# Two-layer network: ternary FFN, state-space scans and mixture of experts

A Trainium2 kernel in raw Bass, and a series of changes to it. Each change is traced through the code, then its result is given.

The four compute engines run the same loop over `BATCH` = 8 elements, each a `front` on the buffers of `FR` followed by a `back` on those of `BK`; the sync engine loads `xin` and stores `xo`. A setup phase first quantizes and folds the weights and is closed by `dve_setup`, `pe_setup`, `act_setup` and `pool_const`. In the loop PE fills PSUM, ScalarE applies activations, the vector engine does norms, scans and residual adds, and GPSIMD does `rstd`, `pre_add` and the products for `dbu`. The buffers are fixed in SBUF and PSUM, and semaphores alone order the engines: a `Signal` counts `per` increments for each element, so `at(i, n)` names the n-th event of element i, and a `Chain` does the same for steps within one engine.

## The inputs

The reference program's inputs, by name, type and shape:

~~~text
L0_attn_x: float32 [8, 512, 128]
L0_attn_W_in: float32 [128, 304]
L0_attn_b_in: float32 [304]
L0_attn_A_log: float32 [16]
L0_attn_W_out: float32 [128, 128]
L0_attn_b_out: float32 [128]
L0_ffn_ln1_g: float32 [128]
L0_ffn_ln1_b: float32 [128]
L0_ffn_w1: float32 [512, 128]
L0_ffn_b1: float32 [512]
L0_ffn_ln2_g: float32 [512]
L0_ffn_ln2_b: float32 [512]
L0_ffn_w2: float32 [128, 512]
L0_ffn_b2: float32 [128]
L1_attn_W_in: float32 [512, 128]
L1_attn_b_in: float32 [512]
L1_attn_conv_w: float32 [256, 1, 3]
L1_attn_conv_b: float32 [256]
L1_attn_W_x: float32 [96, 256]
L1_attn_W_dt: float32 [256, 64]
L1_attn_b_dt: float32 [256]
L1_attn_A_log: float32 [256, 16]
L1_attn_W_out: float32 [128, 256]
L1_attn_b_out: float32 [128]
L1_ffn_W_enc: float32 [128, 256]
L1_ffn_b_enc: float32 [256]
L1_ffn_W_s2c: float32 [256, 64]
L1_ffn_b_s2c: float32 [64]
L1_ffn_Wr: float32 [64, 8]
L1_ffn_br: float32 [8]
L1_ffn_W1: float32 [8, 64, 128]
L1_ffn_b1: float32 [8, 128]
L1_ffn_W2: float32 [8, 128, 64]
L1_ffn_b2: float32 [8, 64]
L1_ffn_W_c2s: float32 [64, 256]
L1_ffn_b_c2s: float32 [256]
L1_ffn_W_dec: float32 [256, 128]
L1_ffn_b_dec: float32 [128]
L1_ffn_ln_g: float32 [128]
L1_ffn_ln_b: float32 [128]
~~~

## The kernel

This version passes the check below. Parts that the changes do not touch are left out, as marked.

~~~python
import numpy as np
import concourse.bass as bass
from concourse import mybir
from contextlib import ExitStack
BATCH, SEQ, D = 8, 512, 128
P = 128
TILES = SEQ // P
HIDDEN = 512
HC = HIDDEN // P
STATES = 16
ENC = 256
EC = ENC // P
MOE = 64
EXPERTS = 8
EH = 128
INNER = 256
IC = INNER // P
RANK = 64
CHUNK = 32
TAPS = 3
EPS = 1e-5
F32 = mybir.dt.float32
BF16 = mybir.dt.bfloat16
ALU = mybir.AluOpType
ACT = mybir.ActivationFunctionType
AX = mybir.AxisListType.X
class Signal:
    def __init__(self, sem, per):
        self.sem, self.per = sem, per
    def at(self, i, n):
        return i * self.per + n
class Chain:
    def __init__(self, eng, sem, per, i):
        self.eng, self.sem, self.per, self.i, self.n = eng, sem, per, i, 0
    def add(self, ins):
        ins.then_inc(self.sem, 1)
        self.n += 1
    def wait(self):
        self.eng.wait_ge(self.sem, self.i * self.per + self.n)
def build(nc, A, out):
    ctx = ExitStack()
    with ctx:
        def sb(name, shape, dt=F32):
            return ctx.enter_context(nc.sbuf_tensor(name, shape, dt))
        def pb(name, shape, dt=F32):
            return ctx.enter_context(nc.psum_tensor(name, shape, dt))
        def sem(name):
            return ctx.enter_context(nc.semaphore(name))
# ... lines 49 to 91 left out
        pool_const = sem("pool_const")
        dve_setup = sem("dve_setup")
        act_setup = sem("act_setup")
        pe_setup = sem("pe_setup")
        class Thread:
            def __init__(self, n, lns, moes, ffns, updates, wide):
                self.n = n
                self.he = wide
                self.x = sb(n + "x", [P, TILES, D])
                self.xp = sb(n + "xp", [P, TILES, D])
                self.st = sb(n + "st", [P, TILES, 6])
                self.mv = sb(n + "mv", [P, TILES, 2])
                self.vv = sb(n + "vv", [P, TILES])
                self.rs = sb(n + "rs", [P, TILES])
                self.z = sb(n + "z", [P, TILES, D])
                self.zT = sb(n + "zT", [P, SEQ])
                self.ps = [pb(f"{n}ps{k}", [P, 512]) for k in range(2)]
                self.po = [pb(f"{n}po{k}", [P, 512]) for k in range(2)]
                norms = lns + moes + ffns
                self.var = Signal(sem(n + "var"), norms)
                self.rstd = Signal(sem(n + "rstd"), norms)
                self.xpre = Signal(sem(n + "xpre"), lns)
                self.x_new = Signal(sem(n + "x_new"), updates)
                self.zn = Signal(sem(n + "zn"), lns * TILES)
                self.zt_ps = Signal(sem(n + "zt_ps"), lns)
                self.zt = Signal(sem(n + "zt"), lns)
                self.s1 = sb(n + "s1", [P, EC, SEQ])
                self.cont = sb(n + "cont", [MOE + 1, SEQ])
                self.lg = sb(n + "lg", [P, TILES, EXPERTS])
                self.mx = sb(n + "mx", [P, TILES])
                self.ex = sb(n + "ex", [P, TILES, EXPERTS])
                self.cmp = sb(n + "cmp", [P, TILES, EXPERTS, EXPERTS])
                self.eq = sb(n + "eq", [P, TILES, EXPERTS, EXPERTS])
                self.rk = sb(n + "rk", [P, TILES, EXPERTS])
                self.sm = sb(n + "sm", [P, TILES])
                self.eo = sb(n + "eo", [P, TILES, MOE + EXPERTS])
                self.gy = sb(n + "gy", [P, EXPERTS, MOE])
                self.eoT = sb(n + "eoT", [MOE + EXPERTS, SEQ])
                self.dd = sb(n + "dd", [P, TILES, D])
                self.enc_ps = Signal(sem(n + "enc_ps"), moes * EC)
                self.s1r = Signal(sem(n + "s1r"), moes * EC)
                self.cont_ps = Signal(sem(n + "cont_ps"), moes)
                self.contr = Signal(sem(n + "contr"), moes)
                self.route_ps = Signal(sem(n + "route_ps"), moes)
                self.lgr = Signal(sem(n + "lgr"), moes)
                self.exr = Signal(sem(n + "exr"), moes)
                self.he_ps = Signal(sem(n + "he_ps"), moes * EXPERTS)
                self.her = Signal(sem(n + "her"), moes * EXPERTS)
                self.ye_ps = Signal(sem(n + "ye_ps"), moes * TILES)
                self.yer = Signal(sem(n + "yer"), moes * TILES)
                self.eor = Signal(sem(n + "eor"), moes)
                self.eoT_ps = Signal(sem(n + "eoT_ps"), moes)
                self.eoTr = Signal(sem(n + "eoTr"), moes)
                self.c2s_ps = Signal(sem(n + "c2s_ps"), moes * EC)
                self.s2r = Signal(sem(n + "s2r"), moes * EC)
                self.dec_ps = Signal(sem(n + "dec_ps"), moes)
                self.ddn = Signal(sem(n + "ddn"), moes)
                self.ddg = Signal(sem(n + "ddg"), moes)
        fwide = sb("fwide", [P, EXPERTS, SEQ])
        bwide = sb("bwide", [P, EXPERTS, SEQ])
        FR = Thread("f_", 4, 1, 2, 3, fwide)
        BK = Thread("b_", 2, 1, 0, 2, bwide)
        w1q, tmp, tmp2 = FR.s1[:, 0, :], BK.s1[:, 0, :], BK.s1[:, 1, :]
        w2q = FR.s1[:, 1, :].rearrange("p (c d) -> p c d", c=HC)
        xin = sb("xin", [P, TILES, D])
        hT = fwide[:, 0:HC, :]
# ... lines 158 to 173 left out
        az_ps = Signal(sem("az_ps"), 1)
        as_ps = Signal(sem("as_ps"), 1)
        bcd_r = Signal(sem("bcd_r"), 1)
        gz_r = Signal(sem("gz_r"), 1)
# ... lines 178 to 188 left out
        dlt = sb("dlt", [RANK, SEQ])
        bc = sb("bc", [96, 3, SEQ])
        bch = sb("bch", [96, 2, SEQ], BF16)
        bc3 = sb("bc3", [96, SEQ], BF16)
        dab = sb("dab", [P, IC, SEQ])
        dex = sb("dex", [P, IC, SEQ])
        cth = dex
        delta = sb("delta", [P, IC, SEQ])
        du = cv[:, 1, :, :]
        dA = sb("dA", [P, 2, IC * SEQ])
        bbc = sb("bbc", [P, 2, SEQ])
        dbu = sb("dbu", [P, 2, IC * SEQ])
        hs = bwide[:, 0:4, :].rearrange("p (b c) t -> p b (c t)", b=2)
        hc = bwide[:, 4:8, :].rearrange("p (b c) t -> p b (c t)", b=2)
        yg = u2
        xo = sb("xo", [P, TILES, D])
        handed = Signal(sem("handed"), 1)
        min_ps = Signal(sem("min_ps"), 2 * IC)
        min_r = Signal(sem("min_r"), 2 * IC)
        rth_r = Signal(sem("rth_r"), 1)
        cv_r = Signal(sem("cv_r"), 1)
        cth_r = Signal(sem("cth_r"), 1)
        u2_r = Signal(sem("u2_r"), 1)
        mx_ps = Signal(sem("mx_ps"), 1)
        dlt_r = Signal(sem("dlt_r"), 1)
        bcf_r = Signal(sem("bcf_r"), 1)
        bc3_r = Signal(sem("bc3_r"), 3)
        mdt_ps = Signal(sem("mdt_ps"), IC)
        mrelu_r = Signal(sem("mrelu_r"), IC)
        mabs_r = Signal(sem("mabs_r"), IC)
        mln_r = Signal(sem("mln_r"), 1)
        delta_r = Signal(sem("delta_r"), 1)
        du_r = Signal(sem("du_r"), 1)
        dA_r = Signal(sem("dA_r"), STATES)
        bbc_ps = Signal(sem("bbc_ps"), STATES)
        bbc_r = Signal(sem("bbc_r"), STATES)
        cbc_ps = Signal(sem("cbc_ps"), STATES)
        dbu_r = Signal(sem("dbu_r"), STATES)
        hs_r = Signal(sem("hs_r"), STATES)
        hc_r = Signal(sem("hc_r"), STATES)
        sum_ps = Signal(sem("sum_ps"), STATES)
        yg_r = Signal(sem("yg_r"), 1)
        mo_ps = Signal(sem("mo_ps"), 1)
        xo_free = Signal(sem("xo_free"), 16)
        dve_f, dve_b = sem("dve_f"), sem("dve_b")
        act_f, act_b = sem("act_f"), sem("act_b")
        block = ctx.enter_context(nc.Block())
        row = lambda ap: ap.rearrange("(a n) -> a n", a=1)
        col = lambda ap: ap.rearrange("(p a) -> p a", a=1)
        tiles = lambda ap: ap.rearrange("(q p) d -> p q d", p=P)
        NLOADS = [0]
        @block.sync
        def _(sp):
            def load(dst, src):
                sp.dma_start(dst, src).then_inc(loads, 16)
                NLOADS[0] += 1
            load(w1[:, :], A["w1T"])
            load(tmp2[:, :], A["w2T"])
            load(columns[:, :], A["columns"])
            load(ln1g[:, :], col(A["L0_ffn_ln1_g"]))
            load(ln1b[:, :], col(A["L0_ffn_ln1_b"]))
            load(bias2[:, :], row(A["L0_ffn_b2"]).broadcast_to([P, D]))
            load(aw_z[:, :], A["L0_attn_W_in"][:, D:2 * D])
            load(ab_z[:, :], col(A["L0_attn_b_in"][D:2 * D]))
            load(aw_o[:, :], A["L0_attn_W_out"])
            load(ab_o[:, :], row(A["L0_attn_b_out"]).broadcast_to([P, D]))
            load(w_enc[:, :], A["L1_ffn_W_enc"])
            load(w_s2c[:, :, :], A["L1_ffn_W_s2c"].rearrange("(c p) m -> p c m", p=P))
            load(b_s2c[:, :], col(A["L1_ffn_b_s2c"]))
            load(w_r[0:MOE, :], A["L1_ffn_Wr"])
            load(w_r[MOE:MOE + 1, :], row(A["L1_ffn_br"]))
            load(w_e1[0:MOE, :, :], A["L1_ffn_W1"].rearrange("e m h -> m e h"))
            load(w_e1[MOE:MOE + 1, :, :], A["L1_ffn_b1"].rearrange("(a e) h -> a e h", a=1))
            load(w_e2[:, :, :], A["L1_ffn_W2"].rearrange("e h m -> h e m"))
            load(b_e2[:, :], A["moe_b2T"])
            load(w_c2s[0:MOE, :], A["L1_ffn_W_c2s"])
            load(w_dec[:, :, :], A["L1_ffn_W_dec"].rearrange("(c p) d -> p c d", p=P))
            load(b_dec[:, :], row(A["L1_ffn_b_dec"]).broadcast_to([P, D]))
            load(mlng[:, :], row(A["L1_ffn_ln_g"]).broadcast_to([P, D]))
            load(mlnb[:, :], row(A["L1_ffn_ln_b"]).broadcast_to([P, D]))
            load(mw_in[:, :], A["mamba_W_inT"])
            load(m_cw[:, :, :], A["L1_attn_conv_w"].rearrange("(c p) a k -> p c (a k)", p=P))
            load(mw_x[:, :, :], A["mamba_W_xT"].rearrange("(c p) m -> p c m", p=P))
            load(mw_dt[:, :], A["mamba_W_dtT"])
            load(mA[:, :, :], A["L1_attn_A_log"].rearrange("(c p) n -> p c n", p=P))
            load(mw_o[:, :, :], A["mamba_W_outT"].rearrange("(c p) d -> p c d", p=P))
            load(mb_o[:, :], row(A["L1_attn_b_out"]).broadcast_to([P, D]))
            sp.wait_ge(pool_const, 1)
            for k in range(3):
                at, of = 32 * k, 2 * D + STATES * k
                load(aw_s[:, at:at + STATES], A["L0_attn_W_in"][:, of:of + STATES])
                load(ab_s[at:at + STATES, :], col(A["L0_attn_b_in"][of:of + STATES]))
            load(aA[64:64 + STATES, :], col(A["L0_attn_A_log"]))
            assert NLOADS[0] == N_LOADS
            sp.dma_start(xin[:, :, :], tiles(A["L0_attn_x"][0, :, :])).then_inc(x_in.sem, 16)
            with sp.Fori(1, BATCH) as i:
                sp.wait_ge(FR.x_new.sem, FR.x_new.at(i - 1, 1))
                sp.dma_start(xin[:, :, :], tiles(A["L0_attn_x"][i, :, :])).then_inc(x_in.sem, 16)
                sp.wait_ge(BK.x_new.sem, BK.x_new.at(i, 0))
                sp.dma_start(tiles(out[i - 1, :, :]), xo[:, :, :]).then_inc(xo_free.sem, 16)
            sp.wait_ge(BK.x_new.sem, BK.x_new.at(BATCH, 0))
            sp.dma_start(tiles(out[BATCH - 1, :, :]), xo[:, :, :]).then_inc(xo_free.sem, 16)
            sp.wait_ge(xo_free.sem, 16 * BATCH)
        @block.gpsimd
        def _(pool):
            n = [0]
            def step(ins):
                ins.then_inc(iota_done, 1)
                n[0] += 1
                pool.wait_ge(iota_done, n[0])
            step(pool.memset(ab_s[:, :], 0.0))
            step(pool.memset(aA[:, :], 0.0))
            pool.memset(aw_s[:, :], 0.0).then_inc(pool_const, 1)
            pool.wait_ge(pool_const, 1)
            step(pool.memset(ones[:, :], 1.0))
            step(pool.memset(mean512[:, :], 1.0 / HIDDEN))
            step(pool.memset(neg_half[:, :], -0.5))
            step(pool.memset(xc[:, :, 0:TAPS - 1], 0.0))
            step(pool.memset(FR.cont[MOE:MOE + 1, :], 1.0))
            step(pool.memset(BK.cont[MOE:MOE + 1, :], 1.0))
            for k in range(2):
                starts = dA[:, k, :].rearrange("p (c t) -> p c t", t=CHUNK)[:, :, 0:1]
                step(pool.memset(starts, 0.0))
            step(pool.memset(ident[:, :], 0.0))
            step(pool.affine_select(out=ident[:, :], in_=ident[:, :], compare_op=ALU.not_equal, fill=1.0,
                                    base=0, pattern=[[-1, P]], channel_multiplier=1))
            step(pool.memset(earlier[:, :, :], 0.0))
            step(pool.affine_select(out=earlier[:, :, :], in_=earlier[:, :, :], compare_op=ALU.is_ge, fill=1.0,
                                    base=0, pattern=[[-1, EXPERTS], [1, EXPERTS]], channel_multiplier=0))
            step(pool.memset(sel[:, :, :], 0.0))
            for piece in range(3):
                step(pool.affine_select(out=sel[:, :, :], in_=sel[:, :, :], compare_op=ALU.not_equal, fill=1.0,
                                        base=-32 * piece, pattern=[[-1, 2 * STATES], [0, P]],
                                        channel_multiplier=1))
            pool.memset(w2[:, :, P:P + 2], 1.0 / HIDDEN).then_inc(pool_const, 1)
            pool.wait_ge(dve_setup, 2)
            def rstd(T, i, k, src, dst):
                pool.wait_ge(T.var.sem, T.var.at(i, k + 1))
                pool.tensor_tensor(out=dst, in0=src, in1=neg_half[:, :], op=ALU.pow).then_inc(T.rstd.sem, 1)
            def pre_add(T, i, l, x, bias, after):
                after()
                b = bias[:, :].rearrange("p (a d) -> p a d", a=1).broadcast_to([P, TILES, D])
                pool.tensor_tensor(out=T.xp[:, :, :], in0=x[:, :, :], in1=b,
                                   op=ALU.add).then_inc(T.xpre.sem, 1)
            def front(i):
                T = FR
                pre_add(T, i, 0, xin, bias2, lambda: (pool.wait_ge(x_in.sem, x_in.at(i, 16)),
                                                      pool.wait_ge(T.x_new.sem, T.x_new.at(i, 0))))
                rstd(T, i, 0, T.vv[:, :], T.rs[:, :])
                rstd(T, i, 1, fvar[:, :], frs[:, :])
                pre_add(T, i, 1, T.x, ab_o, lambda: pool.wait_ge(T.x_new.sem, T.x_new.at(i, 1)))
                rstd(T, i, 2, T.vv[:, :], T.rs[:, :])
                pre_add(T, i, 2, T.x, bias2, lambda: pool.wait_ge(T.x_new.sem, T.x_new.at(i, 2)))
                rstd(T, i, 3, T.vv[:, :], T.rs[:, :])
                rstd(T, i, 4, fvar[:, :], frs[:, :])
                pre_add(T, i, 3, T.x, mlnb, lambda: pool.wait_ge(T.x_new.sem, T.x_new.at(i, 3)))
                rstd(T, i, 5, T.vv[:, :], T.rs[:, :])
                moe(T, i, 6)
            def moe(T, i, k):
                rstd(T, i, k, T.vv[:, :], T.rs[:, :])
                pool.wait_ge(T.ddn.sem, T.ddn.at(i, 1))
                g = mlng[:, :].rearrange("p (a d) -> p a d", a=1).broadcast_to([P, TILES, D])
                pool.tensor_tensor(out=T.dd[:, :, :], in0=T.dd[:, :, :], in1=g,
                                   op=ALU.mult).then_inc(T.ddg.sem, 1)
            def back(i):
                T = BK
                pre_add(T, i, 0, T.x, mb_o, lambda: (pool.wait_ge(handed.sem, handed.at(i, 1)),
                                                     pool.wait_ge(T.x_new.sem, T.x_new.at(i, 0))))
                rstd(T, i, 0, T.vv[:, :], T.rs[:, :])
                pool.wait_ge(du_r.sem, du_r.at(i, 1))
                for n_ in range(STATES):
                    b = n_ % 2
                    pool.wait_ge(bbc_r.sem, bbc_r.at(i, n_ + 1))
                    pool.wait_ge(hs_r.sem, hs_r.at(i, max(n_ - 1, 0)))
                    in1 = bbc[:, b, :].rearrange("p (a t) -> p a t", a=1).broadcast_to([P, IC, SEQ])
                    pool.tensor_tensor(out=dbu[:, b, :].rearrange("p (c t) -> p c t", c=IC),
                                       in0=du[:, :, :], in1=in1, op=ALU.mult).then_inc(dbu_r.sem, 1)
                pre_add(T, i, 1, T.x, mlnb, lambda: pool.wait_ge(T.x_new.sem, T.x_new.at(i, 1)))
                rstd(T, i, 1, T.vv[:, :], T.rs[:, :])
                moe(T, i, 2)
            with pool.Fori(0, BATCH) as i:
                front(i)
                back(i)
        @block.vector
        def _(dve):
            n = [0]
            def step(ins):
                ins.then_inc(dve_f, 1)
                n[0] += 1
                dve.wait_ge(dve_f, n[0])
            dve.wait_ge(loads, 16 * N_LOADS)
            dve.wait_ge(pool_const, 2)
            w2v = tmp2[:, :]
            dve.wait_ge(pe_setup, 2)
            for k, w in enumerate((w1[:, :], w2v)):
                q = qs[:, 4 * k:4 * k + 4]
                step(dve.tensor_scalar(out=q[:, 0:1], in0=FR.ps[k][:, 0:1], scalar1=1.0 / (D * HIDDEN),
                                       scalar2=1e-5, op0=ALU.mult, op1=ALU.max))
                step(dve.reciprocal(out=q[:, 1:2], in_=q[:, 0:1]))
                step(dve.tensor_scalar(out=tmp[:, :], in0=w, scalar1=q[:, 1:2], scalar2=-0.5,
                                       op0=ALU.mult, op1=ALU.is_lt))
                step(dve.tensor_scalar(out=w, in0=w, scalar1=q[:, 1:2], scalar2=0.5,
                                       op0=ALU.mult, op1=ALU.is_gt))
                step(dve.tensor_tensor(out=w, in0=w, in1=tmp[:, :], op=ALU.subtract))
                dst = w1q[:, :] if k == 0 else w2q[:, :, :].rearrange("p c d -> p (c d)")
                step(dve.tensor_scalar(out=dst, in0=w, scalar1=q[:, 0:1], scalar2=None, op0=ALU.mult))
            step(dve.tensor_scalar(out=w1[:, :], in0=w1q[:, :], scalar1=ln1g[:, 0:1], scalar2=None, op0=ALU.mult))
            for c in range(HC):
                step(dve.tensor_scalar(out=w2[:, c, 0:P], in0=w2q[:, c, :], scalar1=ln2g[:, c:c + 1],
                                       scalar2=None, op0=ALU.mult))
                step(dve.tensor_scalar(out=tmp[:, c * P:(c + 1) * P], in0=w2q[:, c, :],
                                       scalar1=ln2b[:, c:c + 1], scalar2=None, op0=ALU.mult))
            for a in (b_enc[:, :], w_s2c[:, :, :], b_c2s[:, :], w_dec[:, :, :], mlng[:, :], mlnb[:, :],
                      mw_x[:, :, :]):
                step(dve.tensor_scalar(out=a, in0=a, scalar1=0.5, scalar2=None, op0=ALU.mult))
            step(dve.tensor_scalar(out=mw_o[:, :, :], in0=mw_o[:, :, :], scalar1=0.25, scalar2=None, op0=ALU.mult))
            dve.wait_ge(act_setup, 4)
            step(dve.tensor_scalar(out=mA[:, :, :], in0=mA[:, :, :], scalar1=-1.0, scalar2=None, op0=ALU.mult))
            step(dve.tensor_scalar(out=aA[:, :], in0=aA[:, :], scalar1=-1.0, scalar2=None, op0=ALU.mult))
            dve.memset(qs[:, 3:4], 0.0).then_inc(dve_setup, 1)
            dve.wait_ge(pe_setup, 3)
            for c in range(HC):
                step(dve.tensor_tensor(out=w2[:, c, 0:P], in0=w2[:, c, 0:P], in1=FR.po[0][:, 0:P],
                                       op=ALU.subtract))
            step(dve.tensor_tensor(out=bias2[:, :], in0=bias2[:, :], in1=FR.po[0][:, P:2 * P], op=ALU.add))
            step(dve.tensor_scalar(out=bias2[:, :], in0=bias2[:, :], scalar1=0.5, scalar2=None, op0=ALU.mult))
            step(dve.tensor_tensor(out=b1[:, :], in0=b1[:, :], in1=FR.po[0][:, 2 * P:2 * P + HC], op=ALU.add))
            step(dve.tensor_tensor(out=b_dec[:, :], in0=b_dec[:, :], in1=FR.po[1][:, 0:P], op=ALU.add))
            step(dve.tensor_tensor(out=b_s2c[:, :], in0=b_s2c[:, :], in1=FR.po[1][0:MOE, P:P + 1], op=ALU.add))
            step(dve.tensor_copy(out=w_c2s[MOE:MOE + EXPERTS, :], in_=FR.ps[1][0:EXPERTS, 0:ENC]))
            dve.memset(qs[:, 3:4], 0.0).then_inc(dve_setup, 1)
            SET = n[0]
            def norm(T, ch, i, l, k, x, double, sig=None):
                for q in range(TILES):
                    ch.add(dve.bn_stats(out=T.st[:, q, :], in_=x[:, q, :]))
                ch.wait()
                dve.memset(T.vv[:, 0:1], 0.0)
                for q in range(TILES):
                    ch.add(dve.bn_aggr(out=T.mv[:, q, :], in_=T.st[:, q, :]))
                ch.wait()
                s1, s2 = (1.0 + EPS, EPS * EPS) if double else (1.0, EPS)
                dve.tensor_scalar(out=T.vv[:, :], in0=T.mv[:, :, 1], scalar1=s1, scalar2=s2,
                                  op0=ALU.mult, op1=ALU.add).then_inc(T.var.sem, 1)
                dve.wait_ge(T.rstd.sem, T.rstd.at(i, k + 1))
                for q in range(TILES):
                    ins = dve.tensor_scalar(out=(T.z if sig is None else T.dd)[:, q, :], in0=x[:, q, :],
                                            scalar1=T.mv[:, q, 0:1], scalar2=T.rs[:, q:q + 1],
                                            op0=ALU.subtract, op1=ALU.mult)
                    if sig is None:
                        ins.then_inc(T.zn.sem, 1)
                    elif q < TILES - 1:
                        ch.add(ins)
                    else:
                        ins.then_inc(sig.sem, 1)
            def ffn(ch, i, f, l, k, x, x_ready):
                T = FR
# ... lines 445 to 464 left out
                dve.tensor_scalar(out=fvar[:, :], in0=fvar[:, :], scalar1=EPS, scalar2=None,
                                  op0=ALU.max).then_inc(T.var.sem, 1)
                dve.wait_ge(T.rstd.sem, T.rstd.at(i, k + 2))
                ch.add(dve.tensor_scalar(out=frs[:, :], in0=frs[:, :], scalar1=0.5, scalar2=None, op0=ALU.mult))
                ch.wait()
                dve.wait_ge(T.xpre.sem, T.xpre.at(i, l + 1))
                for q in range(TILES):
# ... lines 472 to 476 left out
                    else:
                        ins.then_inc(T.x_new.sem, 1)
            def attn(ch, i):
                T = FR
                dve.wait_ge(T.x_new.sem, T.x_new.at(i, 1))
                norm(T, ch, i, 1, 2, T.x, False)
                R = slice(64, 64 + STATES)
                dve.wait_ge(bcd_r.sem, bcd_r.at(i, 1))
                dve.wait_ge(aln_r.sem, aln_r.at(i, 1))
                dve.scalar_tensor_tensor(out=adt[R, 2, :], in0=bcd[R, :], scalar=0.0, in1=adt[R, 1, :],
                                         op0=ALU.max, op1=ALU.add).then_inc(adelta_r.sem, 1)
                dve.wait_ge(adA_r.sem, adA_r.at(i, 1))
                ch.add(dve.tensor_tensor_scan(out=ah[32:32 + STATES, :], data0=adA[:, :], data1=bcd[0:STATES, :],
# ... lines 490 to 497 left out
                for q in range(TILES):
# ... lines 499 to 503 left out
                    else:
                        ins.then_inc(T.x_new.sem, 1)
            def moe(T, ch, i, l, k, dst, dst_sem, free):
                dve.wait_ge(T.x_new.sem, T.x_new.at(i, l))
                norm(T, ch, i, l, k, T.x, False)
                dve.wait_ge(T.cont_ps.sem, T.cont_ps.at(i, 1))
# ... lines 510 to 573 left out
            def front(i):
                ch = Chain(dve, dve_f, DVE_F, i)
                ch.n = SET
                T = FR
                def first():
                    dve.wait_ge(x_in.sem, x_in.at(i, 16))
                ffn(ch, i, 0, 0, 0, xin, first)
                attn(ch, i)
                ffn(ch, i, 1, 2, 3, T.x, lambda: dve.wait_ge(T.x_new.sem, T.x_new.at(i, 2)))
                def free():
                    dve.wait_ge(BK.x_new.sem, BK.x_new.at(i, 0))
                moe(T, ch, i, 3, 5, BK.x, handed, free)
                assert ch.n - SET == DVE_F, ch.n - SET
            def back(i):
                ch = Chain(dve, dve_b, DVE_B, i)
                T = BK
# ... lines 590 to 616 left out
                R = slice(64, 96)
# ... lines 618 to 627 left out
                for c in range(IC):
                    dve.wait_ge(mabs_r.sem, mabs_r.at(i, c + 1))
                    dve.tensor_scalar(out=delta[:, c, :], in0=T.ps[c][:, :], scalar1=mb_dt[:, c:c + 1],
                                      scalar2=0.0, op0=ALU.add, op1=ALU.max).then_inc(mrelu_r.sem, 1)
                dve.wait_ge(mln_r.sem, mln_r.at(i, 1))
                dve.wait_ge(mrelu_r.sem, mrelu_r.at(i, IC))
# ... lines 634 to 638 left out
                def read_out(n_):
                    b = n_ % 2
                    dve.wait_ge(cbc_ps.sem, cbc_ps.at(i, n_ + 1))
                    dve.wait_ge(hs_r.sem, hs_r.at(i, n_ + 1))
                    if n_ >= 2:
                        dve.wait_ge(sum_ps.sem, sum_ps.at(i, n_ - 1))
# ... lines 645 to 648 left out
                for n_ in range(STATES):
# ... lines 650 to 654 left out
                    dve.tensor_tensor_scan(out=hs[:, b, :], data0=dA[:, b, :], data1=dbu[:, b, :],
                                           initial=0.0, op0=ALU.mult, op1=ALU.add).then_inc(hs_r.sem, 1)
                    if n_ >= 1:
                        read_out(n_ - 1)
# ... lines 659 to 668 left out
                dve.tensor_tensor(out=T.x[:, :, :], in0=T.ps[0][:, :].rearrange("p (q d) -> p q d", q=TILES),
                                  in1=T.xp[:, :, :], op=ALU.add).then_inc(T.x_new.sem, 1)
                def free():
                    dve.wait_ge(xo_free.sem, xo_free.at(i, 0))
                moe(T, ch, i, 1, 1, xo, T.x_new, free)
                assert ch.n == DVE_B, ch.n
            with dve.Fori(0, BATCH) as i:
                front(i)
                back(i)
        @block.scalar
        def _(act):
            act.wait_ge(loads, 16 * N_LOADS)
            act.activation(out=tmp[:, :], in_=w1[:, :], func=ACT.Abs, accum_out=qs[:, 2:3]).then_inc(act_setup, 1)
            act.wait_ge(act_setup, 1)
            act.activation(out=tmp[:, :], in_=tmp2[:, :], func=ACT.Abs, accum_out=qs[:, 6:7]).then_inc(act_setup, 1)
            act.preload_act_table_set("natural_log_exp_and_others")
            act.activation(out=mA[:, :, :], in_=mA[:, :, :], func=ACT.Exp).then_inc(act_setup, 1)
            act.activation(out=aA[:, :], in_=aA[:, :], func=ACT.Exp).then_inc(act_setup, 1)
            act.wait_ge(dve_setup, 2)
            def zt(T, i, l):
                act.wait_ge(T.zt_ps.sem, T.zt_ps.at(i, l + 1))
                act.activation(out=T.zT[:, :], in_=T.ps[0][:, :], func=ACT.Copy).then_inc(T.zt.sem, 1)
            def ffn(i, f, l):
                act.preload_act_table(ACT.Gelu)
                zt(FR, i, l)
                for c in range(HC):
                    act.wait_ge(h_ps.sem, h_ps.at(i, f * HC + c + 1))
                    act.activation(out=hT[:, c, :], in_=FR.ps[(c + 1) % 2][:, :], func=ACT.Gelu,
                                   bias=b1[:, c:c + 1]).then_inc(h_r.sem, 1)
            def attn(i):
                T = FR
                R = slice(64, 64 + STATES)
                zt(T, i, 1)
                act.wait_ge(az_ps.sem, az_ps.at(i, 1))
                act.activation(out=gz[:, :], in_=T.ps[1][:, :], func=ACT.Gelu, bias=ab_z[:, :]).then_inc(gz_r.sem, 1)
                act.preload_act_table_set("natural_log_exp_and_others")
                act.wait_ge(as_ps.sem, as_ps.at(i, 1))
                act.activation(out=bcd[:, :], in_=T.ps[0][0:96, :], func=ACT.Identity,
                               bias=ab_s[:, :]).then_inc(bcd_r.sem, 1)
                ch = Chain(act, act_f, ACT_F, i)
                act.wait_ge(bcd_r.sem, bcd_r.at(i, 1))
                ch.add(act.activation(out=adt[R, 0, :], in_=bcd[R, :], func=ACT.Abs))
                ch.wait()
                ch.add(act.activation(out=adt[R, 0, :], in_=adt[R, 0, :], func=ACT.Exp, scale=-1.0))
                ch.wait()
                act.activation(out=adt[R, 1, :], in_=adt[R, 0, :], func=ACT.Ln, bias=1.0).then_inc(aln_r.sem, 1)
                act.wait_ge(adelta_r.sem, adelta_r.at(i, 1))
                act.activation(out=adA[:, :], in_=adt[R, 2, :], func=ACT.Exp,
                               scale=aA[R, :]).then_inc(adA_r.sem, 1)
                assert ch.n == ACT_F
            def moe(T, i, l):
                act.preload_act_table(ACT.Exp)
                zt(T, i, l)
                for c in range(EC):
                    act.wait_ge(T.enc_ps.sem, T.enc_ps.at(i, c + 1))
                    act.activation(out=T.s1[:, c, :], in_=T.ps[(c + 1) % 2][:, :], func=ACT.Tanh,
                                   bias=b_enc[:, c:c + 1], scale=0.5).then_inc(T.s1r.sem, 1)
                for e in range(EXPERTS):
                    act.wait_ge(T.he_ps.sem, T.he_ps.at(i, e + 1))
                    act.activation(out=T.he[:, e, :], in_=T.ps[(e + 1) % 2][:, :],
                                   func=ACT.Relu).then_inc(T.her.sem, 1)
                    if e == 3:
                        act.wait_ge(T.lgr.sem, T.lgr.at(i, 1))
                        act.activation(out=T.ex[:, :, :], in_=T.lg[:, :, :], func=ACT.Exp).then_inc(T.exr.sem, 1)
                act.wait_ge(T.eoT_ps.sem, T.eoT_ps.at(i, 1))
                act.activation(out=T.eoT[:, :], in_=T.ps[0][0:MOE + EXPERTS, :],
                               func=ACT.Copy).then_inc(T.eoTr.sem, 1)
                for c in range(EC):
                    act.wait_ge(T.c2s_ps.sem, T.c2s_ps.at(i, c + 1))
                    act.activation(out=T.s1[:, c, :], in_=T.ps[(c + 1) % 2][:, :], func=ACT.Tanh,
                                   bias=b_c2s[:, c:c + 1], scale=0.5).then_inc(T.s2r.sem, 1)
            def front(i):
                ffn(i, 0, 0)
                attn(i)
                ffn(i, 1, 2)
                moe(FR, i, 3)
            def back(i):
                T = BK
                zt(T, i, 0)
                for c in range(2 * IC):
                    act.wait_ge(min_ps.sem, min_ps.at(i, c + 1))
# ... lines 750 to 770 left out
                for n_ in range(STATES):
# ... lines 772 to 776 left out
                    if n_ >= 2:
                        act.wait_ge(hs_r.sem, hs_r.at(i, n_ - 1))
                    for c in range(IC):
                        dst = dA[:, b, c * SEQ:(c + 1) * SEQ].rearrange("p (k t) -> p k t", t=CHUNK)[:, :, 1:]
# ... lines 781 to 787 left out
                moe(T, i, 1)
            with act.Fori(0, BATCH) as i:
                front(i)
                back(i)
        @block.tensor
        def _(pe):
            pe.wait_ge(pool_const, 2)
            for k in range(2):
                pe.wait_ge(act_setup, k + 1)
                pe.matmul(FR.ps[k][:, 0:1], lhsT=ones[:, :], rhs=qs[:, 4 * k + 2:4 * k + 3],
                          start=True, stop=True).then_inc(pe_setup, 1)
            pe.wait_ge(dve_setup, 1)
            def total(dst, lhs, rhs, m):
                for c in range(m):
                    last = pe.matmul(dst, lhsT=lhs(c), rhs=rhs(c), start=(c == 0), stop=(c == m - 1))
                return last
            total(FR.po[0][:, 0:P], lambda c: mean512[:, :], lambda c: w2[:, c, 0:P], HC)
            total(FR.po[0][:, P:2 * P], lambda c: ones[:, :], lambda c: tmp[:, c * P:(c + 1) * P], HC)
            for j in range(HC):
                pe.matmul(FR.po[0][:, 2 * P + j:2 * P + j + 1], lhsT=w1q[:, j * P:(j + 1) * P], rhs=ln1b[:, :],
                          start=True, stop=True)
            total(FR.po[1][:, 0:P], lambda c: ones[:, :], lambda c: w_dec[:, c, :], EC)
            total(FR.po[1][0:MOE, P:P + 1], lambda c: w_s2c[:, c, :], lambda c: ones[:, 0:1], EC)
            pe.matmul(FR.ps[1][0:EXPERTS, 0:ENC], lhsT=b_e2[:, :], rhs=w_c2s[0:MOE, :],
                      start=True, stop=True).then_inc(pe_setup, 1)
            pe.wait_ge(dve_setup, 2)
            def zt(T, i, l):
                for q in range(TILES):
                    pe.wait_ge(T.zn.sem, T.zn.at(i, l * TILES + q + 1))
                    last = pe.transpose(T.ps[0][:, q * P:(q + 1) * P], in_=T.z[:, q, :], identity=ident[:, :])
                last.then_inc(T.zt_ps.sem, 1)
                pe.wait_ge(T.zt.sem, T.zt.at(i, l + 1))
            def ffn(i, f, l):
                T = FR
                zt(T, i, l)
                for c in range(HC):
                    if c >= 2:
                        pe.wait_ge(h_r.sem, h_r.at(i, f * HC + c - 1))
                    pe.matmul(T.ps[(c + 1) % 2][:, :], lhsT=w1[:, c * P:(c + 1) * P], rhs=T.zT[:, :],
                              start=True, stop=True).then_inc(h_ps.sem, 1)
                pe.wait_ge(h_r.sem, h_r.at(i, f * HC + HC))
                pe.wait_ge(sq_r.sem, sq_r.at(i, f * HC + HC))
                for q in range(TILES):
                    o = T.po[q // 2][:, (q % 2) * 256:(q % 2) * 256 + P + 2]
                    for c in range(HC):
                        pe.matmul(o[:, 0:P + 1], lhsT=hT[:, c, q * P:(q + 1) * P], rhs=w2[:, c, 0:P + 1],
                                  start=(c == 0), stop=(c == HC - 1))
                    for c in range(HC):
                        last = pe.matmul(o[:, P + 1:P + 2], lhsT=sq[:, c, q * P:(q + 1) * P],
                                         rhs=w2[:, c, P + 1:P + 2], start=(c == 0), stop=(c == HC - 1))
                last.then_inc(fo_ps.sem, 1)
            def attn(i):
                T = FR
                zt(T, i, 1)
                pe.matmul(T.ps[1][:, :], lhsT=aw_z[:, :], rhs=T.zT[:, :], start=True, stop=True).then_inc(az_ps.sem, 1)
                pe.matmul(T.ps[0][0:96, :], lhsT=aw_s[:, :], rhs=T.zT[:, :], start=True,
                          stop=True).then_inc(as_ps.sem, 1)
                pe.wait_ge(gz_r.sem, gz_r.at(i, 1))
                for q in range(TILES):
# ... lines 847 to 853 left out
            def moe(T, i, l):
                zt(T, i, l)
                for c in range(EC):
                    pe.matmul(T.ps[(c + 1) % 2][:, :], lhsT=w_enc[:, c * P:(c + 1) * P], rhs=T.zT[:, :],
                              start=True, stop=True).then_inc(T.enc_ps.sem, 1)
                pe.wait_ge(T.s1r.sem, T.s1r.at(i, EC))
                for c in range(EC):
                    last = pe.matmul(T.ps[0][0:MOE, :], lhsT=w_s2c[:, c, :], rhs=T.s1[:, c, :],
                                     start=(c == 0), stop=(c == EC - 1))
                last.then_inc(T.cont_ps.sem, 1)
                pe.wait_ge(T.contr.sem, T.contr.at(i, 1))
                for q in range(TILES):
                    last = pe.matmul(T.po[0][:, q * EXPERTS:(q + 1) * EXPERTS],
                                     lhsT=T.cont[:, q * P:(q + 1) * P], rhs=w_r[:, :], start=True, stop=True)
                last.then_inc(T.route_ps.sem, 1)
                for e in range(EXPERTS):
                    if e >= 2:
                        pe.wait_ge(T.her.sem, T.her.at(i, e - 1))
                    pe.matmul(T.ps[(e + 1) % 2][:, :], lhsT=w_e1[:, e, :], rhs=T.cont[:, :],
                              start=True, stop=True).then_inc(T.he_ps.sem, 1)
                pe.wait_ge(T.her.sem, T.her.at(i, EXPERTS))
                pe.wait_ge(T.lgr.sem, T.lgr.at(i, 1))
                for q in range(TILES):
                    if q >= 2:
                        pe.wait_ge(T.yer.sem, T.yer.at(i, q - 1))
                    for e in range(EXPERTS):
                        last = pe.matmul(T.po[q % 2][:, e * MOE:(e + 1) * MOE],
                                         lhsT=T.he[:, e, q * P:(q + 1) * P], rhs=w_e2[:, e, :],
                                         start=True, stop=True)
                    last.then_inc(T.ye_ps.sem, 1)
                pe.wait_ge(T.eor.sem, T.eor.at(i, 1))
                for q in range(TILES):
                    last = pe.transpose(T.ps[0][0:MOE + EXPERTS, q * P:(q + 1) * P], in_=T.eo[:, q, :],
                                        identity=ident[:, :])
                last.then_inc(T.eoT_ps.sem, 1)
                pe.wait_ge(T.eoTr.sem, T.eoTr.at(i, 1))
                for c in range(EC):
                    pe.matmul(T.ps[(c + 1) % 2][:, :], lhsT=w_c2s[:, c * P:(c + 1) * P], rhs=T.eoT[:, :],
                              start=True, stop=True).then_inc(T.c2s_ps.sem, 1)
                pe.wait_ge(T.s2r.sem, T.s2r.at(i, EC))
                for q in range(TILES):
                    for c in range(EC):
                        last = pe.matmul(T.po[0][:, q * P:(q + 1) * P], lhsT=T.s1[:, c, q * P:(q + 1) * P],
                                         rhs=w_dec[:, c, :], start=(c == 0), stop=(c == EC - 1))
                last.then_inc(T.dec_ps.sem, 1)
            def front(i):
                ffn(i, 0, 0)
                attn(i)
                ffn(i, 1, 2)
                moe(FR, i, 3)
            def back(i):
                T = BK
                zt(T, i, 0)
                for c in range(2 * IC):
                    if c >= 2:
# ... lines 909 to 924 left out
                def add_up(n_):
                    pe.wait_ge(hc_r.sem, hc_r.at(i, n_ + 1))
                    for c in range(IC):
                        last = pe.matmul(T.po[c][:, :], lhsT=ident[:, :], rhs=hc[:, n_ % 2, c * SEQ:(c + 1) * SEQ],
                                         start=(n_ == 0), stop=(n_ == STATES - 1))
                    last.then_inc(sum_ps.sem, 1)
# ... lines 931 to 947 left out
                last.then_inc(mo_ps.sem, 1)
                pe.wait_ge(T.x_new.sem, T.x_new.at(i, 1))
                moe(T, i, 1)
            with pe.Fori(0, BATCH) as i:
                front(i)
                back(i)
N_LOADS = 31 + 7
COLUMNS = {"L0_ffn_ln2_g": HC, "L0_ffn_ln2_b": HC, "L0_ffn_b1": HC, "L1_ffn_b_enc": EC, "L1_ffn_b_c2s": EC,
           "L1_attn_b_in": 2 * IC, "L1_attn_conv_b": IC, "L1_attn_b_dt": IC}
COLUMNS_AT = [sum(list(COLUMNS.values())[:k]) for k in range(len(COLUMNS))]
N_COLUMNS = sum(COLUMNS.values())
DVE_F, DVE_B = 79, 52
ACT_F, ACT_B = 2, 1 + STATES
def kernel(**inputs):
# ... lines 962 to 975 left out
    A = {k: nc.dram_tensor(k, v.shape, F32, kind="ExternalInput").ap() for k, v in a.items()}
    out = nc.dram_tensor("out", (BATCH, SEQ, D), F32, kind="ExternalOutput").ap()
    build(nc, A, out)
    r = run_bass_kernel_spmd(nc, [a], core_ids=[0])
    return r.results[0]["out"]
~~~

## The check

Each version is built for the chip and then run in the instruction-level simulator with its race detector on. The run must end, and the outputs must be finite and agree with the reference within bounds. A version can fail by a data race (a PSUM bank conflict among them), a semaphore race, a deadlock, NaN or inf, wrong values, a read of memory that it has not written, or a refusal by the build. The simulator fills memory that was never written with NaN and refuses most reads of bytes that still belong to an earlier tile.

## Change 1, to the kernel above

~~~diff
--- before.py
+++ after.py
@@ -25,10 +25,10 @@
 ACT = mybir.ActivationFunctionType
 AX = mybir.AxisListType.X
 class Signal:
-    def __init__(self, sem, per):
-        self.sem, self.per = sem, per
+    def __init__(self, sem, per, start=0):
+        self.sem, self.per, self.start = sem, per, start
     def at(self, i, n):
-        return i * self.per + n
+        return i * self.per + n + self.start
 class Chain:
     def __init__(self, eng, sem, per, i):
         self.eng, self.sem, self.per, self.i, self.n = eng, sem, per, i, 0
@@ -111,7 +111,7 @@
                 self.var = Signal(sem(n + "var"), norms)
                 self.rstd = Signal(sem(n + "rstd"), norms)
                 self.xpre = Signal(sem(n + "xpre"), lns)
-                self.x_new = Signal(sem(n + "x_new"), updates)
+                self.x_new = Signal(sem(n + "x_new"), updates, 1)
                 self.zn = Signal(sem(n + "zn"), lns * TILES)
                 self.zt_ps = Signal(sem(n + "zt_ps"), lns)
                 self.zt = Signal(sem(n + "zt"), lns)
@@ -229,7 +229,7 @@
         sum_ps = Signal(sem("sum_ps"), STATES)
         yg_r = Signal(sem("yg_r"), 1)
         mo_ps = Signal(sem("mo_ps"), 1)
-        xo_free = Signal(sem("xo_free"), 16)
+        xo_free = Signal(sem("xo_free"), 16, 1)
         dve_f, dve_b = sem("dve_f"), sem("dve_b")
         act_f, act_b = sem("act_f"), sem("act_b")
         block = ctx.enter_context(nc.Block())
@@ -288,7 +288,7 @@
                 sp.dma_start(tiles(out[i - 1, :, :]), xo[:, :, :]).then_inc(xo_free.sem, 16)
             sp.wait_ge(BK.x_new.sem, BK.x_new.at(BATCH, 0))
             sp.dma_start(tiles(out[BATCH - 1, :, :]), xo[:, :, :]).then_inc(xo_free.sem, 16)
-            sp.wait_ge(xo_free.sem, 16 * BATCH)
+            sp.wait_ge(xo_free.sem, xo_free.at(BATCH, 0))
         @block.gpsimd
         def _(pool):
             n = [0]
@@ -418,6 +418,8 @@
             step(dve.tensor_copy(out=w_c2s[MOE:MOE + EXPERTS, :], in_=FR.ps[1][0:EXPERTS, 0:ENC]))
             dve.memset(qs[:, 3:4], 0.0).then_inc(dve_setup, 1)
             SET = n[0]
+            for sig in (FR.x_new, BK.x_new, xo_free):
+                dve.sem_inc(sig.sem, sig.start)
             def norm(T, ch, i, l, k, x, double, sig=None):
                 for q in range(TILES):
                     ch.add(dve.bn_stats(out=T.st[:, q, :], in_=x[:, q, :]))
~~~

The change gives `Signal` a start value, sets it to 1 for both `x_new` signals and `xo_free`, has the vector engine raise those semaphores by it after setup, and adapts the final store wait. Two things are to be checked: whether every wait on the `x_new` semaphores counts the start value, and whether `xo_free` may combine a 1 from the vector engine with 16 per store.

`FR.x_new` has `per` 3 and `BK.x_new` 2, and both start at 1, so `at(i, n)` is 3i+n+1 and 2i+n+1. The printed waits on them, on sync, GPSIMD, vector and PE, go through `at`, and `dve.sem_inc(sig.sem, sig.start)` supplies the 1 once. Waits that asked for 0 at element 0 now ask for 1, such as the first `pre_add`. The 1 is added before `dve.Fori`, behind `loads`, `pool_const`, `pe_setup` and `act_setup`, all of which rise before any main loop, so no circle forms.

`xo_free` gets that 1 and 16 per store. The first store waits for `BK.x_new.at(1, 0)`, 3, which needs two updates from the vector loop, so the 1 is already in. The Trainium skill (DMA: Bandwidth & Descriptors) says that only a DMA's full 16 means landed data. It also asks for a zero start and multiples of 16; here the thresholds move with the start. With one increment missing, i stores give 16i, below `xo_free.at(i, 0)`, 16i+1. The final 129 is 1 + 8 · 16, the whole sum.

Verdict: it passes the check.

Result: the version passed the check.

## Change 2, to the kernel above

This one passes the check and is taken as given; a later change starts from it.

~~~diff
--- before.py
+++ after.py
@@ -203,6 +203,7 @@
         yg = u2
         xo = sb("xo", [P, TILES, D])
         handed = Signal(sem("handed"), 1)
+        bx_free = Signal(sem("bx_free"), 1)
         min_ps = Signal(sem("min_ps"), 2 * IC)
         min_r = Signal(sem("min_r"), 2 * IC)
         rth_r = Signal(sem("rth_r"), 1)
@@ -422,7 +423,6 @@
                 for q in range(TILES):
                     ch.add(dve.bn_stats(out=T.st[:, q, :], in_=x[:, q, :]))
                 ch.wait()
-                dve.memset(T.vv[:, 0:1], 0.0)
                 for q in range(TILES):
                     ch.add(dve.bn_aggr(out=T.mv[:, q, :], in_=T.st[:, q, :]))
                 ch.wait()
@@ -689,7 +689,6 @@
                 act.wait_ge(T.zt_ps.sem, T.zt_ps.at(i, l + 1))
                 act.activation(out=T.zT[:, :], in_=T.ps[0][:, :], func=ACT.Copy).then_inc(T.zt.sem, 1)
             def ffn(i, f, l):
-                act.preload_act_table(ACT.Gelu)
                 zt(FR, i, l)
                 for c in range(HC):
                     act.wait_ge(h_ps.sem, h_ps.at(i, f * HC + c + 1))
@@ -701,8 +700,8 @@
                 zt(T, i, 1)
                 act.wait_ge(az_ps.sem, az_ps.at(i, 1))
                 act.activation(out=gz[:, :], in_=T.ps[1][:, :], func=ACT.Gelu, bias=ab_z[:, :]).then_inc(gz_r.sem, 1)
+                act.wait_ge(as_ps.sem, as_ps.at(i, 1))
                 act.preload_act_table_set("natural_log_exp_and_others")
-                act.wait_ge(as_ps.sem, as_ps.at(i, 1))
                 act.activation(out=bcd[:, :], in_=T.ps[0][0:96, :], func=ACT.Identity,
                                bias=ab_s[:, :]).then_inc(bcd_r.sem, 1)
                 ch = Chain(act, act_f, ACT_F, i)
@@ -717,8 +716,8 @@
                                scale=aA[R, :]).then_inc(adA_r.sem, 1)
                 assert ch.n == ACT_F
             def moe(T, i, l):
+                zt(T, i, l)
                 act.preload_act_table(ACT.Exp)
-                zt(T, i, l)
                 for c in range(EC):
                     act.wait_ge(T.enc_ps.sem, T.enc_ps.at(i, c + 1))
                     act.activation(out=T.s1[:, c, :], in_=T.ps[(c + 1) % 2][:, :], func=ACT.Tanh,
~~~

## Change 3, on top of change 1

~~~diff
--- before.py
+++ after.py
@@ -359,7 +359,8 @@
                 for n_ in range(STATES):
                     b = n_ % 2
                     pool.wait_ge(bbc_r.sem, bbc_r.at(i, n_ + 1))
-                    pool.wait_ge(hs_r.sem, hs_r.at(i, max(n_ - 1, 0)))
+                    if n_ >= 2:
+                        pool.wait_ge(hs_r.sem, hs_r.at(i, n_ - 1))
                     in1 = bbc[:, b, :].rearrange("p (a t) -> p a t", a=1).broadcast_to([P, IC, SEQ])
                     pool.tensor_tensor(out=dbu[:, b, :].rearrange("p (c t) -> p c t", c=IC),
                                        in0=du[:, :, :], in1=in1, op=ALU.mult).then_inc(dbu_r.sem, 1)
~~~

The change makes the GPSIMD wait on `hs_r` in `back` conditional, so that it is issued only for `n_ >= 2`. Two things are to be checked: whether the writes of `dbu` for `n_` of 0 and 1 are ordered after the previous batch element's last scans, and whether `hs_r.at(i, n_ - 1)` covers the scan that last read the half being overwritten.

GPSIMD writes `dbu[:, b, :]` with `b = n_ % 2`, so `n_` of 0 and 1 overwrite the halves that scans 14 and 15 of the previous element read. The dropped wait there was `hs_r.at(i, 0)`, 16i. GPSIMD's own program still orders them: in the previous element its `pre_add` with `mlnb` waited for `BK.x_new` at 2(i-1)+1+1 = 2i. The vector engine posts that increment with the `tensor_tensor` that writes `T.x` from `T.ps[0]`, behind the whole scan loop. The Trainium skill (PSUM — Partial Sum Buffer) gives VectorE a strict FIFO queue and has an increment attached to an engine instruction fire on its completion. All 16 scans had therefore read `dbu`. Element 0 has no earlier scan.

For `n_ >= 2`, `hs_r.at(i, n_ - 1)` is 16i + `n_` - 1 and counts scans 0 to `n_` - 2 of this element. Scan `n_` - 2 has the parity of `n_`, so it is the last reader of half `b`. At `n_` = 2 the wait covers scan 0, and at 15 it covers scan 13.

Verdict: it passes the check.

Result: the version passed the check.

## Change 4, on top of change 2

This one passes the check and is taken as given; a later change starts from it.

~~~diff
--- before.py
+++ after.py
@@ -203,7 +203,6 @@
         yg = u2
         xo = sb("xo", [P, TILES, D])
         handed = Signal(sem("handed"), 1)
-        bx_free = Signal(sem("bx_free"), 1)
         min_ps = Signal(sem("min_ps"), 2 * IC)
         min_r = Signal(sem("min_r"), 2 * IC)
         rth_r = Signal(sem("rth_r"), 1)
@@ -700,8 +699,8 @@
                 zt(T, i, 1)
                 act.wait_ge(az_ps.sem, az_ps.at(i, 1))
                 act.activation(out=gz[:, :], in_=T.ps[1][:, :], func=ACT.Gelu, bias=ab_z[:, :]).then_inc(gz_r.sem, 1)
+                act.preload_act_table_set("natural_log_exp_and_others")
                 act.wait_ge(as_ps.sem, as_ps.at(i, 1))
-                act.preload_act_table_set("natural_log_exp_and_others")
                 act.activation(out=bcd[:, :], in_=T.ps[0][0:96, :], func=ACT.Identity,
                                bias=ab_s[:, :]).then_inc(bcd_r.sem, 1)
                 ch = Chain(act, act_f, ACT_F, i)
@@ -716,8 +715,8 @@
                                scale=aA[R, :]).then_inc(adA_r.sem, 1)
                 assert ch.n == ACT_F
             def moe(T, i, l):
+                act.preload_act_table(ACT.Exp)
                 zt(T, i, l)
-                act.preload_act_table(ACT.Exp)
                 for c in range(EC):
                     act.wait_ge(T.enc_ps.sem, T.enc_ps.at(i, c + 1))
                     act.activation(out=T.s1[:, c, :], in_=T.ps[(c + 1) % 2][:, :], func=ACT.Tanh,
~~~

## Change 5, on top of change 3

~~~diff
--- before.py
+++ after.py
@@ -288,7 +288,7 @@
                 sp.dma_start(tiles(out[i - 1, :, :]), xo[:, :, :]).then_inc(xo_free.sem, 16)
             sp.wait_ge(BK.x_new.sem, BK.x_new.at(BATCH, 0))
             sp.dma_start(tiles(out[BATCH - 1, :, :]), xo[:, :, :]).then_inc(xo_free.sem, 16)
-            sp.wait_ge(xo_free.sem, xo_free.at(BATCH, 0))
+            sp.wait_ge(xo_free.sem, 16 * BATCH)
         @block.gpsimd
         def _(pool):
             n = [0]
~~~

The change replaces the sync engine's final wait value, `xo_free.at(BATCH, 0)`, with `16 * BATCH`, while `xo_free` keeps its start value of 1. Two things are to be checked: whether the final wait holds until the last store from `xo` has landed, and whether the vector engine's `xo_free.at(i, 0)` waits agree with the start value and the stores counted.

The sync engine issues `BATCH` = 8 stores, each with `.then_inc(xo_free.sem, 16)`, and the vector engine adds `sig.start`, 1, to the same semaphore before its loop. The 1 and seven stores bring it to 113; the last store takes it from 113 to 129. A store of `xo` spans 128 partitions, so it is split over 16 DMA engines, and each adds 1 once its own share has landed. The wait `16 * BATCH` is 128, and 113 + 15 meets it. One engine of the last store may then still be writing its share of `out[BATCH - 1, :, :]`. The count does not tell which engine is missing, so it vouches for no particular bytes.

The vector engine's `xo_free.at(i, 0)` is 16i+1: 1 at element 0, 17 at element 1, 113 at element 7. Each equals the start plus i whole stores, so the waits that guard `xo` agree with the counting.

The sync engine's last wait alone ignores the start. It can pass part-way through the last store's 16 increments, on a chip as well, and the program ends with output still in flight.

Verdict: it fails with a semaphore race.

Result: the version failed with a semaphore race.

~~~text
SemaphoreRace: SP (I-1982) waits for semaphore $199 xo_free >= 128, which can be met part-way through SP (I-122) (incremented it to 129): on hardware the wait may pass before all of it has landed.
~~~

## Change 6, to the kernel above

~~~diff
--- before.py
+++ after.py
@@ -321,7 +321,7 @@
                                         base=-32 * piece, pattern=[[-1, 2 * STATES], [0, P]],
                                         channel_multiplier=1))
             pool.memset(w2[:, :, P:P + 2], 1.0 / HIDDEN).then_inc(pool_const, 1)
-            pool.wait_ge(dve_setup, 2)
+            pool.wait_ge(dve_setup, 1)
             def rstd(T, i, k, src, dst):
                 pool.wait_ge(T.var.sem, T.var.at(i, k + 1))
                 pool.tensor_tensor(out=dst, in0=src, in1=neg_half[:, :], op=ALU.pow).then_inc(T.rstd.sem, 1)
~~~

The change lowers the value of `dve_setup` that GPSIMD awaits before its main loop from 2 to 1. Two things are to be checked: whether `bias2` has its final value before the first `pre_add` in `front` reads it, and whether the other constants that GPSIMD reads, such as `mlng` and `mlnb`, are complete when `dve_setup` reaches 1.

`bias2` gets its last two writes after the vector engine's first `dve.memset(qs[:, 3:4], 0.0).then_inc(dve_setup, 1)`. Behind `dve.wait_ge(pe_setup, 3)`, a `tensor_tensor` adds `FR.po[0][:, P:2 * P]` to it and a `tensor_scalar` halves it; the second `dve_setup` increment follows. GPSIMD now passes at the first increment and enters `front(0)`. Its first `pre_add` reads `bias2` after waiting for `x_in.at(0, 16)`, the load of `xin`, and `T.x_new.at(0, 0)`, which is 0 and already met. Neither wait counts a vector step after the first increment. The vector engine meanwhile stands behind PE's setup matmuls, and nothing makes its add into `bias2` wait for the GPSIMD read, or the read wait for the add.

The other constants are complete at 1. `mlng` and `mlnb` are halved in the `for a in` loop, each `step` awaited, before the first increment. `ab_o` and `mb_o` come from loads, and the vector engine passed `16 * N_LOADS` first. `neg_half` is GPSIMD's own, awaited through `iota_done`. `bias2` alone is read and written unordered, and `T.xp` can take the unfolded bias.

Verdict: it fails with a data race.

Result: the version failed with a data race.

~~~text
RaceCondition: Single-core race (core 0)
WRITE(bias2) without proper synchronization with prior op READ(bias2) which is Pool instruction #27, but this WRITE is only synchronized with Pool instructions through #25.
Prior Instruction I-187 :  PL TensorTensor wait:S[f_x_new]>=R[Pool_tmp_184] out=[dt.float32@f_xp_set:[[512, 128], [1, 512]]] in=[dt.float32@xin_set:[[512, 128], [1, 512]], dt.float32@bias2_set:[[128, 128], [0, 4], [1, 128]]] op=AluOpType.add  update:S[f_xpre]++1
Current Instruction I-410 : DVE TensorTensor wait:S[dve_f]>=35 out=[dt.float32@bias2_set:[[128, 128], [1, 128]]] in=[dt.float32@bias2_set:[[128, 128], [1, 128]], dt.float32@f_po0_set+128:[[512, 128], [1, 128]]] op=AluOpType.add  update:S[dve_f]++1
~~~

## Change 7, on top of change 4

~~~diff
--- before.py
+++ after.py
@@ -321,7 +321,7 @@
                                         base=-32 * piece, pattern=[[-1, 2 * STATES], [0, P]],
                                         channel_multiplier=1))
             pool.memset(w2[:, :, P:P + 2], 1.0 / HIDDEN).then_inc(pool_const, 1)
-            pool.wait_ge(dve_setup, 2)
+            pool.wait_ge(dve_setup, 1)
             def rstd(T, i, k, src, dst):
                 pool.wait_ge(T.var.sem, T.var.at(i, k + 1))
                 pool.tensor_tensor(out=dst, in0=src, in1=neg_half[:, :], op=ALU.pow).then_inc(T.rstd.sem, 1)
@@ -379,8 +379,8 @@
             dve.wait_ge(loads, 16 * N_LOADS)
             dve.wait_ge(pool_const, 2)
             w2v = tmp2[:, :]
-            dve.wait_ge(pe_setup, 2)
             for k, w in enumerate((w1[:, :], w2v)):
+                dve.wait_ge(pe_setup, k + 1)
                 q = qs[:, 4 * k:4 * k + 4]
                 step(dve.tensor_scalar(out=q[:, 0:1], in0=FR.ps[k][:, 0:1], scalar1=1.0 / (D * HIDDEN),
                                        scalar2=1e-5, op0=ALU.mult, op1=ALU.max))
@@ -699,8 +699,8 @@
                 zt(T, i, 1)
                 act.wait_ge(az_ps.sem, az_ps.at(i, 1))
                 act.activation(out=gz[:, :], in_=T.ps[1][:, :], func=ACT.Gelu, bias=ab_z[:, :]).then_inc(gz_r.sem, 1)
+                act.wait_ge(as_ps.sem, as_ps.at(i, 1))
                 act.preload_act_table_set("natural_log_exp_and_others")
-                act.wait_ge(as_ps.sem, as_ps.at(i, 1))
                 act.activation(out=bcd[:, :], in_=T.ps[0][0:96, :], func=ACT.Identity,
                                bias=ab_s[:, :]).then_inc(bcd_r.sem, 1)
                 ch = Chain(act, act_f, ACT_F, i)
@@ -715,8 +715,8 @@
                                scale=aA[R, :]).then_inc(adA_r.sem, 1)
                 assert ch.n == ACT_F
             def moe(T, i, l):
+                zt(T, i, l)
                 act.preload_act_table(ACT.Exp)
-                zt(T, i, l)
                 for c in range(EC):
                     act.wait_ge(T.enc_ps.sem, T.enc_ps.at(i, c + 1))
                     act.activation(out=T.s1[:, c, :], in_=T.ps[(c + 1) % 2][:, :], func=ACT.Tanh,
~~~

The change lowers GPSIMD's `dve_setup` wait to 1, splits the vector engine's `pe_setup` wait into one per weight, and moves two ScalarE table preloads later. Two things are to be checked: whether ScalarE has finished with `tmp` before the vector engine's first pass writes it, and whether `bias2` is final before the first `pre_add` reads it.

ScalarE's setup runs Abs twice, both with `out=tmp[:, :]`: over `w1`, raising `act_setup` to 1, then over `tmp2`, raising it to 2. PE's matmul for k = 0 waits for `act_setup` 1 and posts `pe_setup` 1. In its pass k = 0 the vector engine now waits for `pe_setup` 1, which covers the first Abs only. The second Abs may start once `act_setup` is 1 and is unordered against everything in that pass. The third step there, the `tensor_scalar` with `out=tmp[:, :]` and `op1=ALU.is_lt`, writes the same `BK.s1[:, 0, :]`. On a chip, magnitudes of the second weight can land on the mask that the subtract takes from `w1`.

`bias2` is a second fault. GPSIMD leaves at `dve_setup` 1, and its first `pre_add` waits only for `x_in` and an `x_new` of 0, while the add and the halving of `bias2` come after that increment. The write of `tmp` is met first, being the third vector step of setup, long before `dve_setup` rises.

The preloads cross only waits and a Copy, which every set holds. The two writes of `tmp` have no order.

Verdict: it fails with a data race.

Result: the version failed with a data race.

~~~text
RaceCondition: Single-core race (core 0)
WRITE(b_s1) without proper synchronization with prior op WRITE(b_s1) which is Activation instruction #2, but this WRITE is only synchronized with Activation instructions through #1.
Prior Instruction I-1119 : ACT Activation wait:S[act_setup]>=1 out=[dt.float32@b_s1_set:[[1024, 128], [1, 512]], dt.float32@qs_set+6:[[8, 128], [1, 1]]] in=[dt.float32@b_s1_set+512:[[1024, 128], [1, 512]], 0, 1, 0] func=ActivationFunctionType.Abs  update:S[act_setup]++1
[cut]
~~~
